# Sharing the softmax's subtract and normalise steps between Pool and Vector, with a new exponential order and a split final text-key step in the setup

A Trainium2 kernel in raw Bass, reviewed for correctness before it was run.

## The reference

~~~python
import numpy as np
import jax
import jax.numpy as jnp
def _softmax(x, axis=-1):
    return jax.nn.softmax(x, axis=axis)
def _gelu(x):
    return jax.nn.gelu(x, approximate=True)
def _silu(x):
    return jax.nn.silu(x)
def _sigmoid(x):
    return jax.nn.sigmoid(x)
def _layernorm(x, axis=-1, eps=1e-05):
    m = jnp.mean(x, axis=axis, keepdims=True)
    v = jnp.var(x, axis=axis, keepdims=True)
    return (x - m) / jnp.sqrt(v + eps)
def _scatter_add(tgt, idx, src, axis=0):
    return tgt.at[idx].add(src)
def _segment_sum(src, seg, n):
    return jax.ops.segment_sum(src, seg, n)
kernel_name = 'mk_xattn_seq_d1_seqx_r2_f6096f'
def setup_inputs(seed: int=0):
    np.random.seed(seed)
    _w = jnp.asarray
    def _rec_inputs():
        import jax
        import jax.numpy as jnp
        _rk = jax.random.key(seed)
        x = -0.000296 + 1 * jax.random.normal(jax.random.fold_in(_rk, 1), (8, 1024, 640), jnp.float32)
        _lenS = 1024 - jax.random.randint(jax.random.fold_in(_rk, 7), (8,), 0, max(1, 1024 // 4) + 1, jnp.int32)
        _lenS2 = 64 - jax.random.randint(jax.random.fold_in(_rk, 8), (8,), 0, max(1, 64 // 4) + 1, jnp.int32)
        _ctx_2048P = jax.random.normal(jax.random.fold_in(_rk, 11), (8, 16, 1024), jnp.float32)
        _ctx_2048c = jax.random.dirichlet(jax.random.fold_in(_rk, 511), 0.3 * jnp.ones((16,), jnp.float32), (8, 64))
        _ctx_2048t = jnp.einsum('bsk,bkd->bsd', _ctx_2048c, _ctx_2048P)
        _ctx_2048t = _ctx_2048t * jax.lax.rsqrt(jnp.mean(jnp.square(_ctx_2048t)) + 1e-12) * 0.953939
        ctx_2048 = 0.00118529 + 0.99962 * (_ctx_2048t + 0.3 * jax.random.normal(jax.random.fold_in(_rk, 611), (8, 64, 1024), jnp.float32))
        fside_Bx4x4_0 = jax.random.uniform(jax.random.fold_in(_rk, 12), (8, 4, 4), jnp.float32, 0.0, 0.981965)
        return (x, ctx_2048, fside_Bx4x4_0)
    x, ctx_2048, fside_Bx4x4_0 = _rec_inputs()
    def _L0_xattn_setup():
        import jax, jax.numpy as jnp
        import numpy as np
        HEADS = 20
        NUM_IP_TOKENS = 4
        NUM_DUMMY_TOKENS = 4
        IP_SCALE = 1.0
        ASPECT_RATIO = 1.0
        NEG = -10000.0
        def _grid_hw(seq_len, aspect_ratio):
            width = int((seq_len / aspect_ratio) ** 0.5)
            height = seq_len // width
            while width * height != seq_len:
                if width * height < seq_len:
                    width += 1
                else:
                    width -= 1
                height = seq_len // width
            return (height, width)
        def _sdpa(q, k, v, mask=None):
            dh = q.shape[-1]
            scores = jnp.einsum('bhqd,bhkd->bhqk', q, k) / jnp.sqrt(jnp.asarray(dh, q.dtype))
            if mask is not None:
                scores = scores + mask
            probs = jax.nn.softmax(scores, axis=-1)
            return jnp.einsum('bhqk,bhkd->bhqd', probs, v)
        def _split_heads(x, heads):
            b, l, d = x.shape
            return x.reshape(b, l, heads, d // heads).transpose(0, 2, 1, 3)
        def _merge_heads(x):
            b, h, l, dh = x.shape
            return x.transpose(0, 2, 1, 3).reshape(b, l, h * dh)
        def _ip_mask(bbox, batch_size, seq_len, dtype):
            M = bbox.shape[1]
            height, width = _grid_hw(seq_len, ASPECT_RATIO)
            x = jnp.linspace(0.0, 1.0, width, dtype=dtype)
            y = jnp.linspace(0.0, 1.0, height, dtype=dtype)
            yg, xg = jnp.meshgrid(y, x, indexing='ij')
            xg = xg.reshape(-1)
            yg = yg.reshape(-1)
            x1, y1, x2, y2 = (bbox[..., 0:1], bbox[..., 1:2], bbox[..., 2:3], bbox[..., 3:4])
            inside = (xg >= x1) & (xg <= x2) & (yg >= y1) & (yg <= y2)
            ip_mask = jnp.where(inside, 0.0, NEG).astype(dtype)
            ip_mask = jnp.transpose(ip_mask, (0, 2, 1))[:, None]
            ip_mask = jnp.repeat(ip_mask, NUM_IP_TOKENS // M, axis=-1)
            dummy = jnp.where(jnp.any(inside, axis=1), NEG, 0.0).astype(dtype)
            dummy = jnp.repeat(dummy[:, None, :, None], NUM_DUMMY_TOKENS, axis=-1)
            return jnp.concatenate([dummy, ip_mask], axis=-1)
        key = jax.random.key(seed)
        ks = jax.random.split(key, 12)
        B, S, D, C = (4, 2048, 640, 1024)
        text_len, M = (77, 4)
        hidden_states = jax.random.normal(ks[0], (B, S, D), jnp.float32)
        encoder_hidden_states = jax.random.normal(ks[1], (B, text_len + NUM_IP_TOKENS + NUM_DUMMY_TOKENS, C), jnp.float32)
        p1 = jax.random.uniform(ks[2], (B, M, 2), jnp.float32)
        p2 = jax.random.uniform(ks[3], (B, M, 2), jnp.float32)
        bbox = jnp.concatenate([jnp.minimum(p1, p2), jnp.maximum(p1, p2)], axis=-1)
        s = 0.02
        w_q = jax.random.normal(ks[4], (D, D), jnp.float32) * s
        w_k = jax.random.normal(ks[5], (C, D), jnp.float32) * s
        w_v = jax.random.normal(ks[6], (C, D), jnp.float32) * s
        w_k_ip = jax.random.normal(ks[7], (C, D), jnp.float32) * s
        w_v_ip = jax.random.normal(ks[8], (C, D), jnp.float32) * s
        w_out = jax.random.normal(ks[9], (D, D), jnp.float32) * s
        b_out = jnp.zeros((D,), jnp.float32)
        return {'hidden_states': hidden_states, 'encoder_hidden_states': encoder_hidden_states, 'bbox': bbox, 'w_q': w_q, 'w_k': w_k, 'w_v': w_v, 'w_k_ip': w_k_ip, 'w_v_ip': w_v_ip, 'w_out': w_out, 'b_out': b_out}
    _L0_xattn_all = _L0_xattn_setup()
    _L0_xattn_in = {k: v for k, v in _L0_xattn_all.items() if k in ('w_q', 'w_k', 'w_v', 'w_k_ip', 'w_v_ip', 'w_out', 'b_out')}
    del _L0_xattn_all
    return {'x': x, 'ctx_2048': ctx_2048, 'fside_Bx4x4_0': fside_Bx4x4_0, 'L0_xattn_w_q': _L0_xattn_in['w_q'], 'L0_xattn_w_k': _L0_xattn_in['w_k'], 'L0_xattn_w_v': _L0_xattn_in['w_v'], 'L0_xattn_w_k_ip': _L0_xattn_in['w_k_ip'], 'L0_xattn_w_v_ip': _L0_xattn_in['w_v_ip'], 'L0_xattn_w_out': _L0_xattn_in['w_out'], 'L0_xattn_b_out': _L0_xattn_in['b_out']}
def reference(x, ctx_2048, fside_Bx4x4_0, L0_xattn_w_q, L0_xattn_w_k, L0_xattn_w_v, L0_xattn_w_k_ip, L0_xattn_w_v_ip, L0_xattn_w_out, L0_xattn_b_out):
    import jax
    import jax.numpy as jnp
    def _L0_xattn_ref(hidden_states, encoder_hidden_states, bbox, w_q, w_k, w_v, w_k_ip, w_v_ip, w_out, b_out):
        import jax, jax.numpy as jnp
        import numpy as np
        HEADS = 20
        NUM_IP_TOKENS = 4
        NUM_DUMMY_TOKENS = 4
        IP_SCALE = 1.0
        ASPECT_RATIO = 1.0
        NEG = -10000.0
        def _grid_hw(seq_len, aspect_ratio):
            width = int((seq_len / aspect_ratio) ** 0.5)
            height = seq_len // width
            while width * height != seq_len:
                if width * height < seq_len:
                    width += 1
                else:
                    width -= 1
                height = seq_len // width
            return (height, width)
        def _sdpa(q, k, v, mask=None):
            dh = q.shape[-1]
            scores = jnp.einsum('bhqd,bhkd->bhqk', q, k) / jnp.sqrt(jnp.asarray(dh, q.dtype))
            if mask is not None:
                scores = scores + mask
            probs = jax.nn.softmax(scores, axis=-1)
            return jnp.einsum('bhqk,bhkd->bhqd', probs, v)
        def _split_heads(x, heads):
            b, l, d = x.shape
            return x.reshape(b, l, heads, d // heads).transpose(0, 2, 1, 3)
        def _merge_heads(x):
            b, h, l, dh = x.shape
            return x.transpose(0, 2, 1, 3).reshape(b, l, h * dh)
        def _ip_mask(bbox, batch_size, seq_len, dtype):
            M = bbox.shape[1]
            height, width = _grid_hw(seq_len, ASPECT_RATIO)
            x = jnp.linspace(0.0, 1.0, width, dtype=dtype)
            y = jnp.linspace(0.0, 1.0, height, dtype=dtype)
            yg, xg = jnp.meshgrid(y, x, indexing='ij')
            xg = xg.reshape(-1)
            yg = yg.reshape(-1)
            x1, y1, x2, y2 = (bbox[..., 0:1], bbox[..., 1:2], bbox[..., 2:3], bbox[..., 3:4])
            inside = (xg >= x1) & (xg <= x2) & (yg >= y1) & (yg <= y2)
            ip_mask = jnp.where(inside, 0.0, NEG).astype(dtype)
            ip_mask = jnp.transpose(ip_mask, (0, 2, 1))[:, None]
            ip_mask = jnp.repeat(ip_mask, NUM_IP_TOKENS // M, axis=-1)
            dummy = jnp.where(jnp.any(inside, axis=1), NEG, 0.0).astype(dtype)
            dummy = jnp.repeat(dummy[:, None, :, None], NUM_DUMMY_TOKENS, axis=-1)
            return jnp.concatenate([dummy, ip_mask], axis=-1)
        B, S, D = hidden_states.shape
        residual = hidden_states
        end_pos = encoder_hidden_states.shape[1] - (NUM_IP_TOKENS + NUM_DUMMY_TOKENS)
        text = encoder_hidden_states[:, :end_pos]
        ip_h = encoder_hidden_states[:, end_pos:]
        q = _split_heads(hidden_states @ w_q, HEADS)
        k = _split_heads(text @ w_k, HEADS)
        v = _split_heads(text @ w_v, HEADS)
        out_text = _sdpa(q, k, v)
        out_text = _merge_heads(out_text)
        mask_ip = _ip_mask(bbox, B, S, hidden_states.dtype)
        k_ip = _split_heads(ip_h @ w_k_ip, HEADS)
        v_ip = _split_heads(ip_h @ w_v_ip, HEADS)
        out_ip = _merge_heads(_sdpa(q, k_ip, v_ip, mask=mask_ip))
        out = out_text + IP_SCALE * out_ip
        out = out @ w_out + b_out
        out = out + residual
        return out
    x = _L0_xattn_ref(x, ctx_2048, fside_Bx4x4_0, L0_xattn_w_q, L0_xattn_w_k, L0_xattn_w_v, L0_xattn_w_k_ip, L0_xattn_w_v_ip, L0_xattn_w_out, L0_xattn_b_out)
    return x
_drawn_inputs = setup_inputs
def setup_inputs(seed=0):
    import zlib
    import numpy as np
    out = dict(_drawn_inputs(seed))
    spreads = {'L0_xattn_b_out': (0.0, 0.1)}
    factors = {'L0_xattn_w_k': 2.785}
    for name, (base, spread) in spreads.items():
        noise = np.random.default_rng([zlib.crc32(name.encode()), seed]).standard_normal(out[name].shape)
        drawn = base * np.exp(spread * noise) if base else spread * noise
        out[name] = jnp.asarray(drawn.astype(out[name].dtype))
    for name, factor in factors.items():
        out[name] = (out[name] * factor).astype(out[name].dtype)
    return out
~~~

## The kernel before

This version passed the check below.

Parts that the change does not touch are left out, as marked.

~~~python
from contextlib import ExitStack
import concourse.bass as bass
from concourse import mybir
F32 = mybir.dt.float32
F32R = mybir.dt.float32r
ACT = mybir.ActivationFunctionType
ALU = mybir.AluOpType
AX = mybir.AxisListType
P = 128
HEADS, DH = 20, 32
NIP = 8
BOXES = 4
NEG = -10000.0
GRID = 32
GQ = 512
GT = GQ // P
RING = 4
LOADS = 6
def attention_kernel(nc, xT_dram, textT, ipT, bbox, w_q, w_k, w_v, w_k_ip, w_v_ip, w_out, b_out, grid_x, grid_y, outT):
    B, D, S = xT_dram.shape
    C, TT = textT.shape
    TI = ipT.shape[1]
    NTEXT = TT // B
    KEYS = NTEXT + NIP
    KD, KC = D // P, C // P
    GPB = S // GQ
    NG = B * GPB
    TPB = S // P
    HPT = P // DH
    PAIRS = HEADS // 2
    HP = P // 2
    CW = HPT * KEYS
    SW = HEADS * KEYS
    UNITS = GT * SW // 512
    HALF = D // 2
    PB = 2 * NTEXT
    NPB = B // 2
    SCALE = float(DH) ** -0.5
    x_half = xT_dram.rearrange("b (k p) (h q) -> h b p k q", p=P, q=GQ)
    out_half = outT.rearrange("b (m p) (h q) -> h b m p q", p=P, q=GQ)
    k_scratch = nc.dram_tensor("k_scratch", (P, B, KD * KEYS), F32).ap()
    v_scratch = nc.dram_tensor("v_scratch", (B, KEYS, D), F32).ap()
    whole = ExitStack()
    with whole:
        def sb(name, shape, dt=F32, stack=whole):
            return stack.enter_context(nc.sbuf_tensor(name, shape, dt))
        def sem(name):
            return whole.enter_context(nc.semaphore(name))
        bank = [whole.enter_context(nc.psum_tensor(f"bank{i}", [P, 512], F32)) for i in range(8)]
# ... lines 50 to 64 left out
        l_bank = bank[6:8]
        def wait(eng, s, value):
            if not (isinstance(value, int) and value <= 0):
                eng.wait_ge(s, value)
        def three(dst, a_hi, a_lo, b_hi, b_lo, first, last):
            nc.tensor.matmul(dst, a_hi, b_hi, start=first, stop=False)
# ... lines 71 to 76 left out
        def x_lo_part(dve, g, u, k):
            dve.wait_ge(xT_hi_done, KD * g + k + 1)
            nc.vector.tensor_tensor(x_tile(xT_lo, k), xin[:, u, k, :], x_tile(xT_hi, k).bitcast(F32), ALU.subtract).then_inc(xT_lo_done, 1)
        def q_steps(pe, g, m, k0=0, k1=KD):
            cols = slice(m * P, (m + 1) * P)
            for k in range(k0, k1):
# ... lines 83 to 85 left out
            if k1 == KD:
                ins.then_inc(q_ready, 1)
        def q_hi_part(act, g, m):
            act.wait_ge(q_ready, KD * g + m + 1)
            nc.scalar.activation(qT_hi[:, m, :], l_bank[(m + 1) % 2][:], ACT.Copy).then_inc(q_hi_done, 1)
        def q_lo_part(dve, g, m):
            dve.wait_ge(q_hi_done, KD * g + m + 1)
            nc.vector.tensor_tensor(qT_lo[:, m, :], l_bank[(m + 1) % 2][:], qT_hi[:, m, :].bitcast(F32), ALU.subtract).then_inc(q_lo_done, 1)
        def k_head(t, j):
            return t[j * DH:(j + 1) * DH, :, j, :]
# ... lines 96 to 99 left out
        def k_lo_part(dve, b):
            for j in range(HPT):
                dve.wait_ge(k_hi_built, HPT * b + j + 1)
                nc.vector.tensor_tensor(k_head(k_lo, j), k_raw[j * DH:(j + 1) * DH, :, :], k_head(k_hi, j).bitcast(F32), ALU.subtract).then_inc(k_built, 1)
        def load_k(sp, b):
            sp.dma_start(k_raw[:].rearrange("p m k -> p (m k)"), k_scratch[:, b, :]).then_inc(k_raw_loaded, 16)
        setup = ExitStack()
        with setup:
# ... lines 108 to 158 left out
            mask_step, v_stored, k_stored = sem("mask_step"), sem("v_stored"), sem("k_stored")
            def wait_lo(eng, name, k):
                c = chunks.index((name, k))
                eng.wait_ge(w_lo_done[c % 2], c // 2 + 1)
            REST = D - 512
            IP_BANKS = ((1, 0, 512), (7, 512, 512 + 2 * REST), (0, 512 + 2 * REST, 2 * D))
            with nc.Block() as block:
# ... lines 166 to 197 left out
                @block.gpsimd
                def _(pool):
                    nc.gpsimd.memset(ident[:], 0.0).then_inc(ident_zeroed, 1)
                    pool.wait_ge(ident_zeroed, 1)
                    nc.gpsimd.affine_select(out=ident[:], in_=ident[:], compare_op=ALU.not_equal, fill=1.0, base=0,
                                            pattern=[[-1, P]], channel_multiplier=1).then_inc(ident_made, 1)
                    for buf in (k_hi, k_lo):
                        nc.gpsimd.memset(buf[:].rearrange("p m j k -> p (m j k)").bitcast(F32), 0.0).then_inc(k_zeroed, 1)
                    for c in range(1, len(chunks), 2):
                        hi, lo = split_dst(c)
                        pool.wait_ge(w_hi_done, c + 1)
                        nc.gpsimd.tensor_tensor(lo, w_raw[:, c % LOADS, :], hi.bitcast(F32), ALU.subtract).then_inc(w_lo_done[1], 1)
                @block.scalar
                def _(act):
                    def round_chunk(c):
                        act.wait_ge(w_loaded[c % LOADS], 16 * (c // LOADS + 1))
                        r = ring_place[c]
                        if r is not None and r >= RING:
# ... lines 216 to 220 left out
                            else:
                                k, of_ip = divmod(r - KC, 3)
                                act.wait_ge(w_used, KC - 1 + 3 * k + (3 if of_ip else 1))
                        nc.scalar.activation(split_dst(c)[0], w_raw[:, c % LOADS, :], ACT.Copy).then_inc(w_hi_done, 1)
                    for k in range(KC):
# ... lines 226 to 229 left out
                        if k == 0:
                            act.dma_start(bias[:], b_out).then_inc(small_loaded, 16)
                            act.dma_start(boxes[:].rearrange("p n f -> p (n f)"),
                                          bbox.rearrange("(o b) m f -> o (b m f)", o=1).broadcast_to([P, B * BOXES * 4])).then_inc(small_loaded, 16)
                            act.dma_start(gx[:], grid_x).then_inc(small_loaded, 16)
                            act.dma_start(gy[:], grid_y).then_inc(small_loaded, 16)
# ... lines 236 to 266 left out
                def _(dve):
                    def lo_chunk(c):
                        if c % 2 == 0:
                            hi, lo = split_dst(c)
                            dve.wait_ge(w_hi_done, c + 1)
                            nc.vector.tensor_tensor(lo, w_raw[:, c % LOADS, :], hi.bitcast(F32), ALU.subtract).then_inc(w_lo_done[0], 1)
                    def make_mask():
                        steps = [0]
                        def step(ins):
                            ins.then_inc(mask_step, 1)
                            steps[0] += 1
                            dve.wait_ge(mask_step, steps[0])
# ... lines 279 to 290 left out
                        step(nc.vector.tensor_tensor(ins_all, inside_y[:, 0, :, :], inside_x[:, 0, :].unsqueeze(2).broadcast_to([P, B * BOXES, TPB]), ALU.mult))
                        step(nc.vector.tensor_reduce(any_in[:], inside[:].rearrange("p b m t -> p b t m"), AX.X, ALU.max))
                        mask_b = mask[:].rearrange("p (b t) k -> p b t k", b=B)
                        for n in range(BOXES):
                            nc.vector.tensor_scalar(mask_b[:, :, :, n], any_in[:], NEG, None, ALU.mult)
                            last = nc.vector.tensor_scalar(mask_b[:, :, :, BOXES + n], inside[:, :, n, :], 1.0, -NEG, ALU.subtract, ALU.mult)
                        step(last)
                    for k in range(KC):
                        dve.wait_ge(ctx_hi_done, k + 1)
                        nc.vector.tensor_tensor(ctxT_lo[:, k, :], ctx_raw[:, k % RING, 0:TT], ctxT_hi[:, k, :].bitcast(F32), ALU.subtract)
                        nc.vector.tensor_tensor(ipT_parts[:, k, 1, :], ctx_raw[:, k % RING, TT:TT + TI], ipT_parts[:, k, 0, :].bitcast(F32), ALU.subtract).then_inc(ctx_lo_done, 1)
                        lo_chunk(k)
                        if k == RING:
# ... lines 304 to 306 left out
                    for i in range(NPB):
                        dve.wait_ge(v_text_ready, 2 * i + 2)
                        nc.vector.tensor_copy(v_text[:, i, HALF:D], bank[2 * i + 1][0:PB, 0:HALF]).then_inc(v_text_dve, 1)
                    for c in range(KC + RING - 1, WO0):
                        lo_chunk(c)
                        if chunks[c][0] == "q":
                            x_lo_part(dve, 0, 0, chunks[c][1])
                    for n, (i, c0, c1) in enumerate(IP_BANKS):
                        dve.wait_ge(ip_moved, n + 1)
                        if i == 7:
                            nc.vector.tensor_tensor(v_ip[:, 512:D], bank[i][0:TI, 0:REST], ip_part[:, c0:c0 + REST], ALU.add)
                            nc.vector.tensor_tensor(k_ip[:, 512:D], bank[i][0:TI, REST:2 * REST], ip_part[:, c0 + REST:c1], ALU.add).then_inc(ip_added, 1)
                        else:
                            nc.vector.tensor_tensor((k_ip if i else v_ip)[:, 0:512], bank[i][0:TI, 0:512], ip_part[:, c0:c1], ALU.add).then_inc(ip_added, 1)
                    for m in range(1, KD, 2):
                        dve.wait_ge(k_text_ready, m + 1)
                        nc.vector.tensor_scalar(k_all[:, :, m, 0:NTEXT], bank[2 + m][:, 0:TT].rearrange("p (b k) -> p b k", b=B),
                                                SCALE, None, ALU.mult).then_inc(k_text_dve, 1)
                    for m in range(KD):
                        lo_chunk(WO0 + m)
                        if m < KD - 1:
                            q_lo_part(dve, 0, m)
                        if m == KD - 3:
                            k_lo_part(dve, 0)
                @block.tensor
                def _(pe):
                    for k in range(KC):
                        pe.wait_ge(ctx_lo_done, k + 1)
                        wait_lo(pe, "v", k)
                        s = slot("v", k)
                        for n in range(2 * NPB):
                            toks, cols = slice(n // 2 * PB, (n // 2 + 1) * PB), slice(n % 2 * HALF, (n % 2 + 1) * HALF)
                            ins = three(bank[n][0:PB, 0:HALF], ctxT_hi[:, k, toks], ctxT_lo[:, k, toks], w_hi[:, s, cols], w_lo[:, s, cols],
                                        k == 0, k == KC - 1)
                            if k == KC - 1:
                                ins.then_inc(v_text_ready, 1)
                        if k < KC - 1:
                            ins.then_inc(w_used, 1)
                    def text_keys(k):
                        wait_lo(pe, "k", k)
                        s = slot("k", k)
                        for m in range(KD):
                            if k == 0:
                                pe.wait_ge(v_text_dve if m % 2 else v_text_act, (2 + m) // 2 + 1)
                            rows = slice(m * P, (m + 1) * P)
                            ins = three(bank[2 + m][:, 0:TT], w_hi[:, s, rows], w_lo[:, s, rows], ctxT_hi[:, k, :], ctxT_lo[:, k, :], k == 0, k == KC - 1)
                            if k == KC - 1:
                                ins.then_inc(k_text_ready, 1)
                        if k < KC - 1:
                            ins.then_inc(w_used, 1)
                    def ip_keys_values(k):
                        wait_lo(pe, "v_ip", k)
                        wait_lo(pe, "k_ip", k)
                        sv, sk = slot("v_ip", k), slot("k_ip", k)
                        toks = ipT_parts[:, k, :, :].rearrange("p s t -> p (s t)")
                        for i, c0, c1 in IP_BANKS:
                            if k == 0:
                                pe.wait_ge(v_text_dve if i % 2 else v_text_act, i // 2 + 1)
                            for part in (w_hi, w_lo):
                                if i == 7:
                                    dst = bank[i][:, 0:2 * REST].rearrange("p (w c) -> p w c", w=2)
                                    src = part[:, sv:sk + 1:sk - sv, 512:D]
                                else:
                                    dst, src = bank[i][:], part[:, sk if i else sv, 0:512]
                                ins = nc.tensor.matmul(dst, toks, src, start=k == 0 and part is w_hi, stop=k == KC - 1 and part is w_lo)
                            if k == KC - 1:
                                ins.then_inc(ip_ready, 1)
                        if k < KC - 1:
                            ins.then_inc(w_used, 2)
                    for k in range(KC - 1):
                        text_keys(k)
                        ip_keys_values(k)
                    ip_keys_values(KC - 1)
                    text_keys(KC - 1)
                    pe.wait_ge(ident_made, 1)
                    pe.wait_ge(ip_added, 2)
                    for m in range(KD):
                        ins = nc.tensor.transpose(bank[1][:, m * TI:(m + 1) * TI], k_ip[:, m * P:(m + 1) * P], ident[0:TI, 0:TI])
                    ins.then_inc(k_ipT_ready, 1)
                    for m in range(KD):
                        if m == 0:
                            for k in range(KD):
                                wait_lo(pe, "q", k)
                        elif m == 1:
                            pe.wait_ge(k_text_act, 1)
                        else:
                            pe.wait_ge(q_lo_done, m - 1)
                        q_steps(pe, 0, m)
        res = sb("res", [P, 2, KD, GQ])
        prob = sb("prob", [P, GT * SW])
        pT_hi, pT_lo = sb("pT_hi", [P, 2, GQ], F32R), sb("pT_lo", [P, 2, GQ], F32R)
        pv_part = sb("pv_part", [P, GQ])
        o_raw = sb("o_raw", [P, 2, GQ])
        oT_hi, oT_lo = sb("oT_hi", [P, KD, GQ], F32R), sb("oT_lo", [P, KD, GQ], F32R)
        v_raw = sb("v_raw", [P, D])
        v_parts = sb("v_parts", [P, PAIRS, 2, HP], F32R)
        top, total, inv = sb("top", [P, GT, 2, HEADS]), sb("total", [P, GT, 2, HEADS]), sb("inv", [P, GT, 2, HEADS])
        s_bank, t_bank, v_bank = bank[0:4], bank[2:4], bank[4:6]
        v_raw_loaded, v_zeroed, v_hi_built, v_built = (sem(n) for n in ("v_raw_loaded", "v_zeroed", "v_hi_built", "v_built"))
        score_ready, pT_ready, pv_ready, out_ready = (sem(n) for n in ("score_ready", "pT_ready", "pv_ready", "out_ready"))
        score_copied, exp_done, res_done, pT_hi_done, pv_moved, oT_hi_done = (
            sem(n) for n in ("score_copied", "exp_done", "res_done", "pT_hi_done", "pv_moved", "oT_hi_done"))
        max_done, sum_done, inv_done, pT_lo_done, pv_added, out_done = (
            sem(n) for n in ("max_done", "sum_done", "inv_done", "pT_lo_done", "pv_added", "out_done"))
        mask_added, max_subbed, prob_done, oT_lo_done = (sem(n) for n in ("mask_added", "max_subbed", "prob_done", "oT_lo_done"))
        stored = [sem("stored0"), sem("stored1")]
        def units_for_tile(t):
            return -(-(t + 1) * SW // 512)
        def tile(t):
            return prob[:, t * SW:(t + 1) * SW].rearrange("p (h k) -> p h k", k=KEYS)
        def own_rows(p):
            return (slice(0, HP), slice(HP, P)) if p % 2 == 0 else (slice(HP, P), slice(0, HP))
        def q_ahead(before):
            return 2 if before else 4
        def q_slot(s, before):
            rest = KD - q_ahead(before)
            return [(q_ahead(before) + i // KD, i % KD) for i in range(s * rest, (s + 1) * rest)]
        def q_finished(s, before):
            return [m for m, k in q_slot(s, before) if k == KD - 1]
        def v_head(t, part, j):
            return t[j * HP:(j + 1) * HP, :, part, j * DH:(j + 1) * DH]
        def v_own(j):
            return v_raw[j * HP:(j + 1) * HP, :].rearrange("p (n c) -> p n c", n=PAIRS)[:, :, j * DH:(j + 1) * DH]
        SPANS = ((0, NTEXT), (NTEXT, KEYS))
        with nc.Block() as block:
            @block.sync
            def _(sp):
                def load_v(b):
                    wait(sp, v_built, 2 * b)
                    for h in range(2):
                        sp.dma_start(v_raw[h * KEYS:(h + 1) * KEYS, :], v_scratch[b]).then_inc(v_raw_loaded, 16)
                def group(g, u, b, stores, loads):
                    if loads and u == 0:
                        sp.wait_ge(k_built, HPT * (b + 1))
                        load_k(sp, b + 1)
                    if loads and u == 1:
                        load_v(b + 1)
                    if loads:
# ... lines 445 to 447 left out
                    if stores:
                        for m in range(KD):
                            store(g - 1, 1 - u, b if u else b - 1, m)
                def store(g, u, b, m):
                    sp.wait_ge(out_done, KD * g + m + 1)
# ... lines 453 to 460 left out
                group(NG - 1, 1, B - 1, True, False)
                for m in range(KD):
                    store(NG - 1, 1, B - 1, m)
                for u in range(2):
                    sp.wait_ge(stored[u], 16 * KD * NG // 2)
            @block.gpsimd
            def _(pool):
                def add_mask(g, t):
                    pool.wait_ge(score_copied, UNITS * g + units_for_tile(t))
                    ip = tile(t)[:, :, NTEXT:KEYS]
                    m = mask[:, GT * g + t, :].unsqueeze(1).broadcast_to([P, HEADS, NIP])
                    nc.gpsimd.tensor_tensor(ip, ip, m, ALU.add).then_inc(mask_added, 1)
                def sub_max(g, t):
                    pool.wait_ge(max_done, GT * g + t + 1)
                    for n, (k0, k1) in enumerate(SPANS):
                        s = tile(t)[:, :, k0:k1]
                        m = top[:, t, n, :].unsqueeze(2).broadcast_to([P, HEADS, k1 - k0])
                        ins = nc.gpsimd.tensor_tensor(s, s, m, ALU.subtract)
                    ins.then_inc(max_subbed, 1)
                def normalise(g, t):
                    pool.wait_ge(inv_done, GT * g + t + 1)
                    for n, (k0, k1) in enumerate(SPANS):
                        s = tile(t)[:, :, k0:k1]
                        r = inv[:, t, n, :].unsqueeze(2).broadcast_to([P, HEADS, k1 - k0])
                        ins = nc.gpsimd.tensor_tensor(s, s, r, ALU.mult)
                    ins.then_inc(prob_done, 1)
                def oT_part(g, m):
                    pool.wait_ge(oT_hi_done, KD * g + m + 1)
                    nc.gpsimd.tensor_tensor(oT_lo[:, m, :], o_raw[:, m % 2, :], oT_hi[:, m, :].bitcast(F32), ALU.subtract).then_inc(oT_lo_done, 1)
                def group(g, before):
                    add_mask(g, 0)
                    if before:
                        oT_part(g - 1, KD - 1)
                    add_mask(g, 1)
                    add_mask(g, 2)
                    sub_max(g, 0)
                    add_mask(g, 3)
                    for t in range(1, GT):
                        sub_max(g, t)
                    for t in range(GT):
                        normalise(g, t)
                    for m in range(KD - 1):
                        oT_part(g, m)
                nc.gpsimd.memset(v_parts[:].rearrange("p n s c -> p (n s c)").bitcast(F32), 0.0).then_inc(v_zeroed, 1)
                group(0, False)
                group(1, True)
                with pool.Fori(1, B - 1) as b:
                    group(2 * b, True)
                    group(2 * b + 1, True)
                group(NG - 2, True)
                group(NG - 1, True)
                oT_part(NG - 1, KD - 1)
            @block.scalar
            def _(act):
                def copy_scores(g, u):
                    act.wait_ge(score_ready, UNITS * g + u + 1)
                    nc.scalar.activation(prob[:, u * 512:(u + 1) * 512], s_bank[u % 4][:], ACT.Copy).then_inc(score_copied, 1)
                def exponentials(g, t):
                    act.wait_ge(max_subbed, GT * g + t + 1)
                    nc.scalar.activation(prob[:, t * SW:(t + 1) * SW], prob[:, t * SW:(t + 1) * SW], ACT.Exp).then_inc(exp_done, 1)
                def pT_part(g, p):
                    act.wait_ge(pT_ready, PAIRS * g + p + 1)
                    nc.scalar.activation(pT_hi[:, p % 2, :], t_bank[p % 2][:], ACT.Copy).then_inc(pT_hi_done, 1)
                def move_pv(g, p):
                    act.wait_ge(pv_ready, PAIRS * g + p + 1)
                    own, other = own_rows(p)
                    nc.scalar.activation(pv_part[own, :], v_bank[p % 2][other, :], ACT.Copy).then_inc(pv_moved, 1)
                def oT_part(g, m):
                    act.wait_ge(pv_added, PAIRS * g + 2 * m + 2)
                    nc.scalar.activation(oT_hi[:, m, :], o_raw[:, m % 2, :], ACT.Copy).then_inc(oT_hi_done, 1)
                def residual(g, u, b, m):
# ... lines 532 to 541 left out
                def group(g, u, b, before, more):
                    def split_x(k0, k1):
                        if more:
                            if k0 == 0:
                                act.wait_ge(x_loaded[1 - u], 16 * (b + u + 1))
                                act.wait_ge(q_ready, KD * (g + 1))
                            for k in range(k0, k1):
                                x_hi_part(act, g + 1, 1 - u, k)
                    if not before:
                        split_x(0, KD)
                    for n in range(UNITS):
                        copy_scores(g, n)
                        if n == 1 and before:
                            oT_part(g - 1, KD - 1)
                    if before:
                        split_x(0, 3)
                    for t in range(GT):
                        exponentials(g, t)
                        if before and t == 0:
                            split_x(3, KD)
                        if not before and more and t > 0 and t < 3:
                            q_hi_part(act, g + 1, t - 1)
                    for m in range(KD):
                        residual(g, u, b, m)
                    if u == 0:
                        v_hi_part(b)
                    elif more:
                        act.wait_ge(score_ready, UNITS * (g + 1))
                        k_hi_part(act, b + 1)
                    if more:
                        for m in range(0 if before else 2, q_ahead(before)):
                            q_hi_part(act, g + 1, m)
                    for s in range(KD):
                        pT_part(g, 2 * s)
                        pT_part(g, 2 * s + 1)
                        if s:
                            oT_part(g, s - 1)
                        if more:
                            for m in q_finished(s, before):
                                q_hi_part(act, g + 1, m)
                        move_pv(g, 2 * s)
                        move_pv(g, 2 * s + 1)
                q_hi_part(act, 0, KD - 1)
                group(0, 0, 0, False, True)
                group(1, 1, 0, True, True)
# ... lines 587 to 591 left out
                oT_part(NG - 1, KD - 1)
            @block.vector
            def _(dve):
                def pT_part(g, p):
                    dve.wait_ge(pT_hi_done, PAIRS * g + p + 1)
                    nc.vector.tensor_tensor(pT_lo[:, p % 2, :], t_bank[p % 2][:], pT_hi[:, p % 2, :].bitcast(F32), ALU.subtract).then_inc(pT_lo_done, 1)
                def add_pv(g, p):
                    m, own = p // 2, own_rows(p)[0]
                    if p % 2 == 0:
                        wait(dve, oT_lo_done, KD * g + max(m - 1, 0))
                    dve.wait_ge(pv_moved, PAIRS * g + p + 1)
                    nc.vector.tensor_tensor(o_raw[own, m % 2, :], v_bank[p % 2][own, :], pv_part[own, :], ALU.add).then_inc(pv_added, 1)
                def maxima(g, t):
                    dve.wait_ge(mask_added, GT * g + t + 1)
                    for n, (k0, k1) in enumerate(SPANS):
                        ins = nc.vector.tensor_reduce(top[:, t, n, :], tile(t)[:, :, k0:k1], AX.X, ALU.max)
                    ins.then_inc(max_done, 1)
                def sums(g, t):
                    dve.wait_ge(exp_done, GT * g + t + 1)
                    for n, (k0, k1) in enumerate(SPANS):
                        nc.vector.tensor_reduce(total[:, t, n, :], tile(t)[:, :, k0:k1], AX.X, ALU.add).then_inc(sum_done, 1)
                    dve.wait_ge(sum_done, 2 * (GT * g + t + 1))
                    nc.vector.reciprocal(inv[:, t, :, :], total[:, t, :, :]).then_inc(inv_done, 1)
                def output(g, u, m):
                    if m == 0:
                        dve.wait_ge(res_done, KD * (g + 1))
                    dve.wait_ge(out_ready, KD * g + m + 1)
                    r = res[:, u, m, :]
                    nc.vector.tensor_tensor(r, l_bank[m % 2][:], r, ALU.add).then_inc(out_done, 1)
                def v_lo_part(b):
                    for j in range(2):
                        dve.wait_ge(v_hi_built, 2 * b + j + 1)
                        nc.vector.tensor_tensor(v_head(v_parts, 1, j), v_own(j), v_head(v_parts, 0, j).bitcast(F32), ALU.subtract).then_inc(v_built, 1)
                def group(g, u, b, before, more):
                    def split_x(k0, k1):
                        if more:
                            for k in range(k0, k1):
                                x_lo_part(dve, g + 1, 1 - u, k)
                    if not before:
                        split_x(0, KD)
                    for t in range(GT):
                        maxima(g, t)
                        if before and t == 2:
                            split_x(0, 2)
                    if before:
                        output(g - 1, 1 - u, 0)
                    for t in range(GT):
                        if before and t < 3:
                            split_x(t + 2, t + 3)
                        sums(g, t)
                        if before:
                            output(g - 1, 1 - u, t + 1)
                        if not before and more and t > 0 and t < 3:
                            q_lo_part(dve, g + 1, t - 1)
                    if u == 0:
                        v_lo_part(b)
                    elif more:
                        k_lo_part(dve, b + 1)
                    if more:
                        for m in range(0 if before else 2, q_ahead(before)):
                            q_lo_part(dve, g + 1, m)
                    for s in range(KD):
                        pT_part(g, 2 * s)
                        pT_part(g, 2 * s + 1)
                        if more:
                            for m in q_finished(s, before):
                                q_lo_part(dve, g + 1, m)
                        add_pv(g, 2 * s)
                        add_pv(g, 2 * s + 1)
                q_lo_part(dve, 0, KD - 1)
                group(0, 0, 0, False, True)
                group(1, 1, 0, True, True)
# ... lines 664 to 668 left out
                for m in range(KD):
                    output(NG - 1, 1, m)
            @block.tensor
            def _(pe):
                def score_unit(g, n, b, new_batch):
                    if n < 2:
                        wait(pe, score_copied, UNITS * g)
                    elif n < 4:
                        wait(pe, pT_lo_done, PAIRS * g)
                    else:
                        pe.wait_ge(score_copied, UNITS * g + n - 3)
                    if n == 0 and new_batch:
                        pe.wait_ge(k_built, HPT * (b + 1))
                    for half in range(2):
                        t, m = divmod(2 * n + half, KD)
                        if t == 0:
                            pe.wait_ge(q_lo_done, KD * g + m + 1)
                        q_cols = slice(t * P, (t + 1) * P)
                        keys = [k[:, m, :, :].rearrange("p j k -> p (j k)") for k in (k_hi, k_lo)]
                        ins = three(s_bank[n % 4][:, half * CW:(half + 1) * CW], qT_hi[:, m, q_cols], qT_lo[:, m, q_cols], *keys, True, True)
                    ins.then_inc(score_ready, 1)
                def p_transpose(g, p):
                    if p < 2:
                        pe.wait_ge(score_copied, UNITS * (g + 1))
                    else:
                        pe.wait_ge(pT_lo_done, PAIRS * g + p - 1)
                    for t in range(GT):
                        if p == 0:
                            pe.wait_ge(prob_done, GT * g + t + 1)
                        src = prob[:, t * SW + p * P:t * SW + (p + 1) * P]
                        ins = nc.tensor.transpose(t_bank[p % 2][:, t * P:(t + 1) * P], src, ident[:])
                    ins.then_inc(pT_ready, 1)
                def pv_pair(g, p, b, new_batch):
                    if p == 0 and new_batch:
                        pe.wait_ge(v_built, 2 * (b + 1))
                    wait(pe, pv_added, PAIRS * g + max(p - 1, 0))
                    pe.wait_ge(pT_lo_done, PAIRS * g + p + 1)
                    v = v_parts[:, p, :, :].rearrange("p s c -> p (s c)")
                    nc.tensor.matmul(v_bank[p % 2][:], v, pT_hi[:, p % 2, :], start=True, stop=False)
                    nc.tensor.matmul(v_bank[p % 2][:], v, pT_lo[:, p % 2, :], start=False, stop=True).then_inc(pv_ready, 1)
                def out_tile(g, m, more=True):
                    if m >= 2:
                        pe.wait_ge(out_done, KD * g + m - 1)
                    elif more:
                        pe.wait_ge(q_lo_done, KD * (g + 2))
                    else:
                        pe.wait_ge(out_done, KD * g)
                    cols = slice(m * P, (m + 1) * P)
                    for k in range(KD):
                        if m == 0:
                            pe.wait_ge(oT_lo_done, KD * g + k + 1)
                        ins = three(l_bank[m % 2][:], wo_hi[:, k, cols], wo_lo[:, k, cols], oT_hi[:, k, :], oT_lo[:, k, :], k == 0, k == KD - 1)
                    ins.then_inc(out_ready, 1)
                def group(g, b, new_batch, before, more):
                    for n in range(UNITS):
                        score_unit(g, n, b, new_batch)
                    if before:
                        for m in range(KD):
                            out_tile(g - 1, m)
                    if more:
                        for m in range(q_ahead(before)):
                            if m < 2:
                                wait(pe, out_done, KD * g - (1 if m == 0 else 0))
                            else:
                                pe.wait_ge(q_lo_done, KD * (g + 1) + m - 1)
                            q_steps(pe, g + 1, m)
                    for s in range(KD):
                        p_transpose(g, 2 * s)
                        p_transpose(g, 2 * s + 1)
                        if more:
                            for m, k in q_slot(s, before):
                                if k == 0:
                                    pe.wait_ge(q_lo_done, KD * (g + 1) + m - 1)
# ... lines 742 to 753 left out
_WEIGHTS = ["L0_xattn_w_q", "L0_xattn_w_k", "L0_xattn_w_v", "L0_xattn_w_k_ip", "L0_xattn_w_v_ip", "L0_xattn_w_out"]
def kernel(**inputs):
# ... lines 756 to 775 left out
    for name, a in laid_out.items():
        a = np.ascontiguousarray(a)
        arrays[f"in_{name}"] = a
        args.append(nc.dram_tensor(f"in_{name}", a.shape, mybir.dt.from_np(a.dtype), kind="ExternalInput").ap())
    args.append(nc.dram_tensor("outT", (x.shape[0], x.shape[2], x.shape[1]), F32, kind="ExternalOutput").ap())
# ... lines 781 to 784 left out
~~~

## The change

The version takes one of the four softmax tiles of each query group away from the Pool engine. The Vector engine subtracts the maximum from the last tile and scales it by the inverse sum, and two new semaphores report these steps. The exponentials run in the order 0, 3, 1, 2, so that the Vector engine's tile is ready early and Scalar does not wait for Pool. In the setup, the last text-key step is cut in two around the last image-key/value step, and the tensor engine still has text-key work left while the image results are evacuated.

~~~diff
--- before.py
+++ after.py
@@ -341,12 +341,12 @@
                             if k == KC - 1:
                                 ins.then_inc(v_text_ready, 1)
                         if k < KC - 1:
                             ins.then_inc(w_used, 1)
-                    def text_keys(k):
+                    def text_keys(k, tiles):
                         wait_lo(pe, "k", k)
                         s = slot("k", k)
-                        for m in range(KD):
+                        for m in tiles:
                             if k == 0:
                                 pe.wait_ge(v_text_dve if m % 2 else v_text_act, (2 + m) // 2 + 1)
                             rows = slice(m * P, (m + 1) * P)
                             ins = three(bank[2 + m][:, 0:TT], w_hi[:, s, rows], w_lo[:, s, rows], ctxT_hi[:, k, :], ctxT_lo[:, k, :], k == 0, k == KC - 1)
@@ -373,12 +373,13 @@
                                 ins.then_inc(ip_ready, 1)
                         if k < KC - 1:
                             ins.then_inc(w_used, 2)
                     for k in range(KC - 1):
-                        text_keys(k)
+                        text_keys(k, range(KD))
                         ip_keys_values(k)
+                    text_keys(KC - 1, range(3))
                     ip_keys_values(KC - 1)
-                    text_keys(KC - 1)
+                    text_keys(KC - 1, range(3, KD))
                     pe.wait_ge(ident_made, 1)
                     pe.wait_ge(ip_added, 2)
                     for m in range(KD):
                         ins = nc.tensor.transpose(bank[1][:, m * TI:(m + 1) * TI], k_ip[:, m * P:(m + 1) * P], ident[0:TI, 0:TI])
@@ -408,8 +409,9 @@
             sem(n) for n in ("score_copied", "exp_done", "res_done", "pT_hi_done", "pv_moved", "oT_hi_done"))
         max_done, sum_done, inv_done, pT_lo_done, pv_added, out_done = (
             sem(n) for n in ("max_done", "sum_done", "inv_done", "pT_lo_done", "pv_added", "out_done"))
         mask_added, max_subbed, prob_done, oT_lo_done = (sem(n) for n in ("mask_added", "max_subbed", "prob_done", "oT_lo_done"))
+        last_max_subbed, last_prob_done = sem("last_max_subbed"), sem("last_prob_done")
         stored = [sem("stored0"), sem("stored1")]
         def units_for_tile(t):
             return -(-(t + 1) * SW // 512)
         def tile(t):
@@ -427,8 +429,20 @@
             return t[j * HP:(j + 1) * HP, :, part, j * DH:(j + 1) * DH]
         def v_own(j):
             return v_raw[j * HP:(j + 1) * HP, :].rearrange("p (n c) -> p n c", n=PAIRS)[:, :, j * DH:(j + 1) * DH]
         SPANS = ((0, NTEXT), (NTEXT, KEYS))
+        EXP_ORDER = (0, GT - 1, *range(1, GT - 1))
+        TURN = [EXP_ORDER.index(t) for t in range(GT)]
+        def subtract_top(eng, t):
+            for n, (k0, k1) in enumerate(SPANS):
+                s = tile(t)[:, :, k0:k1]
+                ins = eng.tensor_tensor(s, s, top[:, t, n, :].unsqueeze(2).broadcast_to([P, HEADS, k1 - k0]), ALU.subtract)
+            return ins
+        def scale_by_inv(eng, t):
+            for n, (k0, k1) in enumerate(SPANS):
+                s = tile(t)[:, :, k0:k1]
+                ins = eng.tensor_tensor(s, s, inv[:, t, n, :].unsqueeze(2).broadcast_to([P, HEADS, k1 - k0]), ALU.mult)
+            return ins
         with nc.Block() as block:
             @block.sync
             def _(sp):
                 def load_v(b):
@@ -469,22 +483,8 @@
                     pool.wait_ge(score_copied, UNITS * g + units_for_tile(t))
                     ip = tile(t)[:, :, NTEXT:KEYS]
                     m = mask[:, GT * g + t, :].unsqueeze(1).broadcast_to([P, HEADS, NIP])
                     nc.gpsimd.tensor_tensor(ip, ip, m, ALU.add).then_inc(mask_added, 1)
-                def sub_max(g, t):
-                    pool.wait_ge(max_done, GT * g + t + 1)
-                    for n, (k0, k1) in enumerate(SPANS):
-                        s = tile(t)[:, :, k0:k1]
-                        m = top[:, t, n, :].unsqueeze(2).broadcast_to([P, HEADS, k1 - k0])
-                        ins = nc.gpsimd.tensor_tensor(s, s, m, ALU.subtract)
-                    ins.then_inc(max_subbed, 1)
-                def normalise(g, t):
-                    pool.wait_ge(inv_done, GT * g + t + 1)
-                    for n, (k0, k1) in enumerate(SPANS):
-                        s = tile(t)[:, :, k0:k1]
-                        r = inv[:, t, n, :].unsqueeze(2).broadcast_to([P, HEADS, k1 - k0])
-                        ins = nc.gpsimd.tensor_tensor(s, s, r, ALU.mult)
-                    ins.then_inc(prob_done, 1)
                 def oT_part(g, m):
                     pool.wait_ge(oT_hi_done, KD * g + m + 1)
                     nc.gpsimd.tensor_tensor(oT_lo[:, m, :], o_raw[:, m % 2, :], oT_hi[:, m, :].bitcast(F32), ALU.subtract).then_inc(oT_lo_done, 1)
                 def group(g, before):
@@ -492,14 +492,16 @@
                     if before:
                         oT_part(g - 1, KD - 1)
                     add_mask(g, 1)
                     add_mask(g, 2)
-                    sub_max(g, 0)
-                    add_mask(g, 3)
-                    for t in range(1, GT):
-                        sub_max(g, t)
-                    for t in range(GT):
-                        normalise(g, t)
+                    for t in range(GT - 1):
+                        pool.wait_ge(max_done, GT * g + t + 1)
+                        subtract_top(nc.gpsimd, t).then_inc(max_subbed, 1)
+                        if t == 0:
+                            add_mask(g, GT - 1)
+                    for t in range(GT - 1):
+                        pool.wait_ge(inv_done, GT * g + TURN[t] + 1)
+                        scale_by_inv(nc.gpsimd, t).then_inc(prob_done, 1)
                     for m in range(KD - 1):
                         oT_part(g, m)
                 nc.gpsimd.memset(v_parts[:].rearrange("p n s c -> p (n s c)").bitcast(F32), 0.0).then_inc(v_zeroed, 1)
                 group(0, False)
@@ -515,9 +517,12 @@
                 def copy_scores(g, u):
                     act.wait_ge(score_ready, UNITS * g + u + 1)
                     nc.scalar.activation(prob[:, u * 512:(u + 1) * 512], s_bank[u % 4][:], ACT.Copy).then_inc(score_copied, 1)
                 def exponentials(g, t):
-                    act.wait_ge(max_subbed, GT * g + t + 1)
+                    if t == GT - 1:
+                        act.wait_ge(last_max_subbed, g + 1)
+                    else:
+                        act.wait_ge(max_subbed, (GT - 1) * g + t + 1)
                     nc.scalar.activation(prob[:, t * SW:(t + 1) * SW], prob[:, t * SW:(t + 1) * SW], ACT.Exp).then_inc(exp_done, 1)
                 def pT_part(g, p):
                     act.wait_ge(pT_ready, PAIRS * g + p + 1)
                     nc.scalar.activation(pT_hi[:, p % 2, :], t_bank[p % 2][:], ACT.Copy).then_inc(pT_hi_done, 1)
@@ -554,14 +559,14 @@
                         if n == 1 and before:
                             oT_part(g - 1, KD - 1)
                     if before:
                         split_x(0, 3)
-                    for t in range(GT):
+                    for n, t in enumerate(EXP_ORDER):
                         exponentials(g, t)
-                        if before and t == 0:
+                        if before and n == 0:
                             split_x(3, KD)
-                        if not before and more and t > 0 and t < 3:
-                            q_hi_part(act, g + 1, t - 1)
+                        if not before and n < 2:
+                            q_hi_part(act, g + 1, n)
                     for m in range(KD):
                         residual(g, u, b, m)
                     if u == 0:
                         v_hi_part(b)
@@ -606,12 +611,13 @@
                     for n, (k0, k1) in enumerate(SPANS):
                         ins = nc.vector.tensor_reduce(top[:, t, n, :], tile(t)[:, :, k0:k1], AX.X, ALU.max)
                     ins.then_inc(max_done, 1)
                 def sums(g, t):
-                    dve.wait_ge(exp_done, GT * g + t + 1)
+                    n_done = GT * g + TURN[t] + 1
+                    dve.wait_ge(exp_done, n_done)
                     for n, (k0, k1) in enumerate(SPANS):
                         nc.vector.tensor_reduce(total[:, t, n, :], tile(t)[:, :, k0:k1], AX.X, ALU.add).then_inc(sum_done, 1)
-                    dve.wait_ge(sum_done, 2 * (GT * g + t + 1))
+                    dve.wait_ge(sum_done, 2 * n_done)
                     nc.vector.reciprocal(inv[:, t, :, :], total[:, t, :, :]).then_inc(inv_done, 1)
                 def output(g, u, m):
                     if m == 0:
                         dve.wait_ge(res_done, KD * (g + 1))
@@ -632,18 +638,25 @@
                     for t in range(GT):
                         maxima(g, t)
                         if before and t == 2:
                             split_x(0, 2)
+                    dve.wait_ge(max_done, GT * (g + 1))
+                    subtract_top(nc.vector, GT - 1).then_inc(last_max_subbed, 1)
                     if before:
                         output(g - 1, 1 - u, 0)
-                    for t in range(GT):
-                        if before and t < 3:
-                            split_x(t + 2, t + 3)
+                    else:
+                        q_lo_part(dve, g + 1, 0)
+                    for n, t in enumerate(EXP_ORDER):
+                        if before and n < 3:
+                            split_x(n + 2, n + 3)
                         sums(g, t)
+                        if n == 2:
+                            dve.wait_ge(inv_done, GT * g + TURN[GT - 1] + 1)
+                            scale_by_inv(nc.vector, GT - 1).then_inc(last_prob_done, 1)
                         if before:
-                            output(g - 1, 1 - u, t + 1)
-                        if not before and more and t > 0 and t < 3:
-                            q_lo_part(dve, g + 1, t - 1)
+                            output(g - 1, 1 - u, n + 1)
+                        elif n == 1:
+                            q_lo_part(dve, g + 1, 1)
                     if u == 0:
                         v_lo_part(b)
                     elif more:
                         k_lo_part(dve, b + 1)
@@ -693,9 +706,12 @@
                     else:
                         pe.wait_ge(pT_lo_done, PAIRS * g + p - 1)
                     for t in range(GT):
                         if p == 0:
-                            pe.wait_ge(prob_done, GT * g + t + 1)
+                            if t == GT - 1:
+                                pe.wait_ge(last_prob_done, g + 1)
+                            else:
+                                pe.wait_ge(prob_done, (GT - 1) * g + t + 1)
                         src = prob[:, t * SW + p * P:t * SW + (p + 1) * P]
                         ins = nc.tensor.transpose(t_bank[p % 2][:, t * P:(t + 1) * P], src, ident[:])
                     ins.then_inc(pT_ready, 1)
                 def pv_pair(g, p, b, new_batch):
~~~

## The check

The check is the build for the chip, then a run in the instruction-level simulator with its race detector on. The run must end, and the outputs must be finite and agree with the reference within bounds. The ways it can end:

A. it passes
B. a data race: two accesses to the same memory (SBUF, PSUM or DRAM) that nothing orders, a PSUM bank conflict among them
C. a semaphore race: a wait that different increments can meet, or an increment or clear that is not ordered with a wait and can change what the wait sees
D. deadlock or hang: instructions wait on each other for ever, whether the build finds the cycle, the simulator stops, or the run times out
E. NaN or inf turns up in an output or on the way
F. wrong values: finite, but they differ from the reference by more than the check allows
G. a read of memory that was never written or still holds another tile's data, or an access out of bounds
H. the build refuses the kernel: no space, an operand or instruction that the hardware rules do not allow, or a check of the builder such as low-precision accumulation
I. the chip stops the program with an error

## The review, before the run

With these shapes NTEXT=56, KEYS=64, SW=1280, UNITS=10, KD=5, GT=4 and NG=16. `EXP_ORDER` is (0,3,1,2) and `TURN` is [0,2,3,1].

**Counts per group**
- `max_subbed` and `prob_done` now rise by 3, from Pool for t=0..2. The visible waits use `(GT - 1) * g + t + 1`, which matches.
- `last_max_subbed` and `last_prob_done` rise by 1, from Vector only. Scalar and PE wait for `g + 1`.
- `exp_done` rises by 4 in `EXP_ORDER`. Vector walks the same order and waits for `GT * g + TURN[t] + 1`, and `sum_done` uses twice that.
- `inv_done` rises in the same order. Pool waits for 4g+1, 4g+3 and 4g+4 for tiles 0, 1 and 2. Vector waits for 4g+2 for tile 3. All are correct.
- `mask_added` and `max_done` keep tile order. `add_mask(g, GT - 1)` still follows Pool's first subtract.
- Each of these semaphores has one producer, so no wait can be met by a foreign increment.

**Tile 3 in `prob`**
- Scalar's copies come first, and Pool's mask add waits for all 10 units. Vector's maxima wait for `mask_added`.
- The subtract waits on `dve.wait_ge(max_done, GT * (g + 1))`. This covers the read of `top` on the same engine and the in-place overwrite.
- Only the second reduce increments `max_done`. The old Pool subtract relied on the same in-order completion.
- Scalar's Exp waits for `last_max_subbed`. The scale follows `sums(g, 3)` and an explicit `inv_done` wait.
- PE waits for `last_prob_done` before its first transpose of tile 3. The next group's copies follow Scalar's `pT_ready` waits.
- Tile 3 is columns 3840–5119, disjoint from Pool's tile 2.

**Reuse of `top`, `total`, `inv`**
- The next maxima on `top[:, 3]` follow the subtract through `last_max_subbed`, Exp and `exp_done`.
- The next reciprocal follows the scale through `last_prob_done`, PE, `pT_ready` and `pT_hi_done`.

**Deadlock, steady state**
- Vector's subtract of tile 3 comes before any wait on an exponential, so Scalar's second Exp cannot block.
- Scalar splits x parts 0–2 before Exp 0 and parts 3–4 after it. Vector consumes part 2 at n=0, part 3 at n=1 and part 4 at n=2.
- Outputs 1..4 still follow the four sums, so PE's `out_done` waits are met.

**Deadlock, group 0**
- Scalar does Exp 0, `q_hi(1,0)`, Exp 3, `q_hi(1,1)`. Vector does the subtract, `q_lo(1,0)`, sums 0, sums 3, `q_lo(1,1)`.
- PE's `q_steps(1,0)` and `q_steps(1,1)` need only x parts already split. Steps 2 and 3 wait for `q_lo_done` 6 and 7, which arrive.
- `qT_hi` and `qT_lo` are overwritten only after Scalar has seen all ten `score_ready` increments.
- Dropping `more` is harmless, since group 0 is the only group without `before`.

**Setup**
- The split still gives five `k_text_ready` increments in order m=0..4, and no `w_used` increment at the last k.
- Text banks 2–6 are disjoint from the image banks 0, 1 and 7, so accumulation groups do not collide.
- The second `wait_lo` is already satisfied. q step 0 reuses bank 7 after `ip_added` 2.
- q step 1 reuses bank 6 after `k_text_act` 1, a wait the earlier version already relied on.

**Shapes and numerics**
- The helpers use the same access patterns as the removed Pool code. Vector already takes broadcast operands in `make_mask`.
- All operands start at partition 0, so the quadrant hazard described in the Trainium skill's "VectorE: DVE Perf Modes" does not arise. The arithmetic stays fp32.

**Least trusted place:** the last setup step. PE now needs the last "k" chunk before it finishes the image banks. If Scalar's omitted code waited for `ip_ready` before rounding that chunk, it would hang. Vector's loop finishes every chunk up to `WO0` before its image-bank waits, which suggests that Scalar does the same. Any omitted wait on the old `prob_done` or `max_subbed` counts would also hang.

A 0.91, B 0.03, C 0.01, D 0.03, E 0.003, F 0.007, G 0.003, H 0.005, I 0.002

Forecast: A

## The result

The version passed the check.

## Which parts matter

Each of these was run through the same check:

- the change without its part at lines 636 to 697 (from `if before:`) of the kernel before: deadlocked ("DeadlockException: Deadlock detected! / simulate(): machine quiescent with 73 timeline(s) still parked — deadlock: /   core 0 I-1074: parked on SemWait { wait: SyncWait { sync_type: semaphore, id: 154, ant_name: Some("res_done"), wait_mode: sem_ge_imm, wait_value: Some(5), wait_reg: None }, receive_overhead_ns: 0 }")

## Why

The change holds because every step taken from Pool has a new owner and a new count. The tiles that stay with Pool were recounted as well.

**Tile 3's subtract and Scalar.** In Scalar's code, `exponentials(g, GT - 1)` waits on `act.wait_ge(last_max_subbed, g + 1)`. The only increment is Vector's `subtract_top(nc.vector, GT - 1).then_inc(last_max_subbed, 1)`, which stands before Vector's first `sums`. No wait on an exponential lies in front of it within the group.

The run with the part at lines 636 to 697 left out shows what this pairing carries. That part holds Vector's subtract and scale and PE's wait on `last_prob_done`. Without it, nothing raises `last_max_subbed`.

- In group 0, Scalar passes Exp of tile 0 and `q_hi_part(act, 1, 0)`. It then reaches Exp of tile 3 and needs `last_max_subbed` 1.
- Scalar's `residual` calls come after the exponentials in the code, so group 0's `res_done` never rises.
- The restored Vector loop goes from tile 0 to tile 1, and `sums(0, 1)` needs `exp_done` 3 while only 1 has come.

The tool's parked wait for `res_done` 5 fits this. The printed wait with that value is `output(0, ...)` in Vector's group 1, but Vector stops earlier in code order. The wait named may therefore sit in a line left out. The message does not say which engine it is.

**The order 0, 3, 1, 2.** `exp_done`, `sum_done` and `inv_done` rise in `EXP_ORDER`, and the waits go through `TURN` = [0, 2, 3, 1].

- Pool's wait for tile 1 is `inv_done` 4g+3. With plain `t + 1` it would be 4g+2, which tile 3's reciprocal meets, and Pool could scale tile 1 by an `inv` not yet written (not run).
- With plain `t + 1` in `sums`, Vector at its second turn would wait for `sum_done` 8 in group 0 after only 4 increments of its own, and would hang (not run).

**Counts by three.** `max_subbed` and `prob_done` now rise by 3 a group, and the waits use `(GT - 1) * g + t + 1`. With `GT` left in place, the group 1 waits would ask for one more than the count reaches at that step, and PE or Scalar would end up stuck (not run).

**Same-engine order.** The subtract reads `top` and overwrites what the maxima read. `dve.wait_ge(max_done, GT * (g + 1))` orders both. The scale has its own `inv_done` wait. The Trainium skill's "VectorE: DVE Perf Modes" says that program order on the Vector engine alone does not make a read-after-write safe, so leaving out the `max_done` wait would invite a race (not run). For the scale, tile 1's `sum_done` wait also stands between tile 3's reciprocal and the scale, so the `inv_done` wait makes explicit an order that in-order completion would likely give.

**PE and reuse of `prob`.** PE waits for `last_prob_done` before tile 3's first transpose. Scalar passes every `pT_ready` of the group before the next group's copies overwrite `prob`.

**Group 0's queries.** Scalar runs `q_hi_part` after its first and second exponential. Vector runs `q_lo_part` 0 before any sum and `q_lo_part` 1 after the second. PE's step 2 needs `q_lo_done` 6, which Vector now gives before any `exp_done` wait of its own in that group; Scalar's `q_hi_part` for it still follows Exp of tile 0.

**Setup.** The two calls of `text_keys` at the last k still run m = 0 to 4 in order on banks 2 to 6. The image step uses banks 1, 7 and 0. Neither accumulation group touches the other's bank, and `k_text_ready` still rises to 5 in order.

**Not settled.** No run separates the setup split or the Pool and Scalar parts. Some of Scalar's setup waits are in lines left out, so only the pass of the whole version speaks for those.

## On a chip

The pass does not show what the move gains: by the Trainium skill's "SBUF — State Buffer", a Vector instruction with two SBUF inputs contends with a GpSimd instruction that reads SBUF, and both engines now run such `tensor_tensor` steps on `prob` in the same phase. The order itself rests on semaphores in the code, and on one engine's instructions ending in order where only the second of a pair increments, and not on timing, so nothing shown suggests that a chip would order it differently, but no chip run is shown.

## The review in hindsight

The forecast was right. The deciding step was the count of each semaphore by producer and by group: "`last_max_subbed` and `last_prob_done` rise by 1, from Vector only", together with "Vector's subtract of tile 3 comes before any wait on an exponential, so Scalar's second Exp cannot block." The run with that part left out deadlocks, which is what these sentences predict once Vector's increment is gone.

Working out `TURN` as [0,2,3,1] and setting it against each wait on `exp_done`, `sum_done` and `inv_done` closed the other likely fault.

The review put its least trust in the last setup step, because Scalar's waits there could not be read. That was a fair place for doubt. The pass of the whole version answers it, but no run tests the split by itself.

## What to carry to other kernels

When one of several tiles moves to another engine, recount every wait on the old semaphore with the smaller step per trip, and find the one instruction that raises each new semaphore. Place that instruction, in its own engine's code, before any wait there that depends on its waiter. The run without Vector's half, in which nothing raises `last_max_subbed`, deadlocked with a parked wait on `res_done`, a semaphore the change does not touch. When tiles are processed in a new order, every count that rises in that order must be indexed by the tile's turn and not by its number.
